# A change to a kernel

A Trainium2 kernel in raw Bass. Each change is traced through the code before it is run; then its result is given, and at the end why.

## The inputs

The reference program's inputs, by name, type and shape:

~~~text
x: float32 [6250, 256]
src: int32 [100000]
dst: int32 [100000]
L0_gnn_W1: float32 [6, 256, 256]
L0_gnn_b1: float32 [6, 256]
L0_gnn_g1: float32 [6, 256]
L0_gnn_be1: float32 [6, 256]
L0_gnn_W2: float32 [6, 256, 256]
L0_gnn_b2: float32 [6, 256]
L0_gnn_g2: float32 [6, 256]
L0_gnn_be2: float32 [6, 256]
L0_mix_kln_weight: float32 [8, 1, 32]
L0_mix_kln_bias: float32 [8, 1, 32]
L0_mix_vln_weight: float32 [8, 1, 32]
L0_mix_vln_bias: float32 [8, 1, 32]
L0_ffn_Wr: float32 [256, 8]
L0_ffn_br: float32 [8]
L0_ffn_W1: float32 [8, 256, 256]
L0_ffn_b1: float32 [8, 256]
L0_ffn_g1: float32 [8, 256]
L0_ffn_be1: float32 [8, 256]
L0_ffn_m1: float32 [8, 256]
L0_ffn_v1: float32 [8, 256]
L0_ffn_W2: float32 [8, 256, 256]
L0_ffn_b2: float32 [8, 256]
L0_ffn_g2: float32 [8, 256]
L0_ffn_be2: float32 [8, 256]
L0_ffn_m2: float32 [8, 256]
L0_ffn_v2: float32 [8, 256]
L0_ffn_Wo: float32 [8, 256, 256]
L0_ffn_bo: float32 [8, 256]
~~~

## The kernel

This version passes the check below. Parts that the changes do not touch are left out, as marked.

~~~python
from contextlib import ExitStack
import concourse.bass as bass
from concourse import mybir
ACT = mybir.ActivationFunctionType
ALU = mybir.AluOpType
AX = mybir.AxisListType
I16 = mybir.dt.int16
U16 = mybir.dt.uint16
BF16 = mybir.dt.bfloat16
FP8 = mybir.dt.float8e4
F32 = mybir.dt.float32
F32R = mybir.dt.float32r
I32 = mybir.dt.int32
N = 6250
C = 256
E = 100000
LAYERS = 6
HEADS = 8
EXPERTS = 8
NB = 49
LASTB = N - 128 * (NB - 1)
CH = 500
NCH = 13
HC = 250
NG = 4
GN = CH * NG
GW = 125
GJ = 17
NGW = GN // GW
NGU = NGW * GJ
NHC = (N - GN) // HC
NDC = (N - GN + CH - 1) // CH
NTB = 5
TILES = (NB + NTB - 1) // NTB
RING = 5
# ... lines 36 to 41 stand in the diff
NR = (NGU + 127) // 128
NWA = NWT + NR
CODES = NB * WIN
ROWS = 782
T8ROWS = E // 8 + 1 + 16 * GJ
PKLEN = 8 * (T8ROWS - 1) + 128
TAILR = (PKLEN - E) // 128
TAIL = 1750
NS_0, NS_G, NS_H = 6, 7, 3
FC = 512
NFC = 13
STEPS = NFC * EXPERTS
EC = 125
NEC = E // EC
class Lane:
    def __init__(self, sem):
        self.sem = sem
        self.n = 0
        self.code = []
        self.waited = {}
    def wait(self, *tokens):
        for t in tokens:
            if t is None:
                continue
            sem, value = t
            if self.waited.get(sem.name, 0) < value:
                self.waited[sem.name] = value
                self.code.append(lambda e, sem=sem, value=value: e.wait_ge(sem, value))
    def do(self, fn, *tokens):
        self.wait(*tokens)
# ... lines 72 to 75 left out
    def quiet(self, fn, *tokens):
        self.wait(*tokens)
        self.code.append(fn)
    def dma(self, slot, out, in_, *tokens):
        self.wait(*tokens)
# ... lines 81 to 84 left out
    def dma_words(self, slot, out, in_, *tokens):
        self.wait(*tokens)
# ... lines 87 to 90 left out
    def gather(self, slot, out, table, index, rows, *tokens):
        self.wait(*tokens)
# ... lines 93 to 98 left out
    def last(self):
        return (self.sem, self.n)
# ... lines 101 to 107 left out
def tt(q, out, a, b, op, *w):
    return q.do(lambda e: e.tensor_tensor(out, a, b, op=op), *w)
def tsc(q, out, a, s1, s2, op0, op1, *w):
    if op1 is None:
        return q.do(lambda e: e.tensor_scalar(out, a, s1, None, op0=op0), *w)
    return q.do(lambda e: e.tensor_scalar(out, a, s1, s2, op0=op0, op1=op1), *w)
# ... lines 114 to 125 left out
def add8(q, out, a, b, *w):
    return q.do(lambda e: e.tensor_tensor(out, a, b, op=ALU.add, saturate=False), *w)
def acopy8(q, out, a, *w):
    return q.do(lambda e: e.activation(out, a, ACT.Copy, saturate=False), *w)
# ... lines 130 to 133 left out
def mmd(q, out, lhsT, rhs, start, stop, *w):
    return q.do(lambda e: e.matmul(out, lhsT, rhs, start=start, stop=stop, skip_group_check=True), *w)
def tr(q, out, a, ident, *w):
    return q.do(lambda e: e.transpose(out, a, ident), *w)
def bcast(ap, axis, shape):
    return ap.unsqueeze(axis).to_broadcast(shape)
# ... lines 140 to 145 left out
def gnn_program(nc, x, src, dst, gW1, gb1, gg1, gbe1, gW2, gb2, gg2, gbe2,
# ... lines 147 to 155 left out
    pkd = dram("pkd", [PKLEN], I32)
# ... lines 157 to 159 left out
    ad = dram("ad", [NHC, 128, NB, HC], FP8)
# ... lines 161 to 165 left out
    PS = ctx.enter_context(nc.psum_tensor("PS", [128, 8, 512], F32))
    V, A, T, G, S = (Lane(sem(n)) for n in ("v_m", "a_m", "t_m", "g_m", "s_m"))
# ... lines 168 to 172 left out
    def landed(*names):
        return [(slots[k].sem, slots[k].n) for k in names if k in slots]
    def rows_of(b):
        return 128 if b < NB - 1 else LASTB
    ident = sb("ident", [128, 128], F32)
# ... lines 178 to 181 left out
    flag = sb("flag", [1, 1], I32)
    mid = ExitStack()
    gdst = sb("gdst", [128, NGU], F32, mid)
    gsrc = sb("gsrc", [128, NGU], I32, mid)
    iog = sb("iog", [128, GW], F32, mid)
    after = ExitStack()
# ... lines 188 to 190 left out
    scal = sb("scal", [128, 2, NWT * 128], BF16, mid)
# ... lines 192 to 210 left out
    prm = sb("prm", [120, C], F32, xs)
    diff = sb("diff", [128, 128], I32, xs)
    ii = sb("ii", [128, 256], I32, xs)
    ones = sb("ones", [128, 128], F32, xs)
    e1 = sb("e1", [128, NWA, 128], I32, xs)
    e2 = sb("e2", [128, NWA, 128], I32, xs)
    ti = sb("ti", [128, NWT, 128], I32, xs)
    blk = sb("blk", [128, NWT, 128], I32, xs)
# ... lines 219 to 226 left out
    iot2 = sb("iot2", [128, CODES, 2], BF16, win)
# ... lines 228 to 231 left out
    bad = sb("bad", [128, 4], F32, edg)
    mcol = sb("mcol", [128, 7], I32, edg)
    mcf = sb("mcf", [128, 7], F32, edg)
    thr = sb("thr", [128, NWA, 128], I16, edg)
    less = [sb(f"less{i}", [128, NWA, 128], BF16, edg) for i in range(2)]
# ... lines 237 to 239 left out
    w5i = sb("w5i", [128, NWA], I32, edg)
    cnt2 = sb("cnt2", [128, NWA], F32, edg)
    rowi = sb("rowi", [128, 2, NWA], I32, edg)
    rw = sb("rw", [128, 3, NR], I32, edg)
    gs = sb("gs", [128, NR, 128], F32, edg)
    lastr = sb("lastr", [128, 2, NR], F32, edg)
    off = sb("off", [128, NWA], F32, edg)
    dd = sb("dd", [128, NWA, 128], F32, edg)
    ok = sb("ok", [128, NWT, 128], F32, edg)
    code = sb("code", [128, NWT, 128], F32, edg)
    slo = sb("slo", [128, NWT, 128], F32, edg)
    key = sb("key", [128, NWT, 128], U16, edg)
    eq = [sb(f"eq{i}", [128, NWT, 128], BF16, edg) for i in range(3)]
    b23 = sb("b23", [128, 2 * NWT + NR], F32, edg)
    edg.close()
    U = sb("U", [128, RING, 500], F32R, win)
# ... lines 256 to 259 left out
    bst = sb("bst", [128, 2, N // HC, 6], F32, win)
# ... lines 261 to 265 left out
    A8 = [sb(f"A8{i}", [128, NB, HC], FP8, build) for i in range(2)]
    LB = [sb(f"LB{i}", [128, 2, 128, 2], BF16, build) for i in range(2)]
    RB = [sb(f"RB{i}", [128, 2, CODES, 2], BF16, build) for i in range(2)]
# ... lines 269 to 275 left out
    At = [sb(f"At{i}", [128, 2, NTB, HC], FP8, strm) for i in range(3)]
# ... lines 277 to 283 left out
    def mixer_memory(scope, tag):
# ... lines 285 to 288 left out
        return dict(
# ... lines 290 to 329 left out
    GP = {k: 6 * i for i, k in enumerate(("b1", "g1", "be1", "b2", "g2", "be2"))}
    FP = {k: 36 + 8 * i for i, k in enumerate(("b1", "g1", "be1", "m1", "v1", "b2", "g2", "be2", "m2", "v2"))}
# ... lines 332 to 350 left out
    thi = e1[:, :, :]
    t_thi = G.do(lambda e: e.iota(thi[:, 0:NWT, :], [[128 * WIN, NWT], [WIN, 128]], base=GN, channel_multiplier=0))
    t_thg = G.do(lambda e: e.iota(thi[:, NWT:NWA, :], [[128, NR], [1, 128]], base=0, channel_multiplier=0))
    t_w5i = G.do(lambda e: e.iota(w5i[:, 0:NWT], [[128 * WIN, NWT]], base=GN, channel_multiplier=WIN))
# ... lines 355 to 364 left out
    t_th = copy(V, thr[:, 0:NWT, :], thi[:, 0:NWT, :], t_thi)
    t = window_of(V, thi[:, NWT:NWA, :], t_thg)
    t_th = tsc(V, thr[:, NWT:NWA, :], thi[:, NWT:NWA, :], float(GW), None, ALU.mult, None, t)
    t_mcf = copy(V, mcf[:, :], mcol[:, :], t_mcol)
    t_less = [None, None]
    def count_rows(k):
        t = tsc(V, less[k % 2][:, :, :], thr[:, :, :], mcf[:, k:k + 1], None, ALU.is_gt, None, t_mcf, t_th, t_less[k % 2])
        for c in range(NWA):
            t_less[k % 2] = mmd(T, PS[:, 0, c:c + 1], less[k % 2][:, c, :], oneb[:, :], k == 0 and c == 0,
                                k == 6 and c == NWA - 1, t, t_oneb)
# ... lines 375 to 377 left out
    t_r1f = tsc(V, off[:, :], PS[:, 0, 0:NWA], 128.0, float(E - 128), ALU.mult, ALU.min, t_cnt1)
# ... lines 379 to 381 left out
    t_pkd = S.dma(slot("pkd"), pkd[0:E].rearrange("(p q) -> p q", q=800), srci[:, :], t_pk)
    t_pkd = S.dma(slot("pkd"), pkd[E:PKLEN].rearrange("(p q) -> p q", q=128), tail[:, :], t_tail)
# ... lines 384 to 386 left out
    t_w5 = tsc(V, w5i[:, NWT:NWA], rw[:, 1, :], float(GW), None, ALU.mult, None, t, t_w5i)
    t = stt(V, rw[:, 2, :], rw[:, 1, :], float(-GJ), rw[:, 0, :], ALU.mult, ALU.add, t)
    t_last = tsc(V, lastr[:, 0, :], rw[:, 2, :], float(GJ - 1), None, ALU.is_equal, None, t)
# ... lines 390 to 393 left out
    def norm_scale(g0, g1):
# ... lines 395 to 397 left out
        t_m = tt(V, st[:, b, 2], st[:, b, 2], st[:, b, 5], ALU.add, t)
        t_d2 = stt(V, tmp[:, b], tmp[:, b], 0.25, tmp[:, b], ALU.mult, ALU.mult, t_d)
        t_s = tt(V, st[:, b, 1], st[:, b, 1], st[:, b, 4], ALU.add, t_d)
        t = stt(V, va[:, b], st[:, b, 2], 1.0 / C, tmp[:, b], ALU.mult, ALU.add, t_m, t_d2)
# ... lines 402 to 410 left out
    def norm_scale_g(g0, g1):
# ... lines 412 to 414 left out
        t_m = tt(G, st[:, b, 2], st[:, b, 2], st[:, b, 5], ALU.add, t)
        t_d = tt(G, tmp[:, b], tmp[:, b], tmp[:, b], ALU.mult, t_d)
        t_m = tsc(G, st[:, b, 2], st[:, b, 2], 1.0 / C, 1e-5, ALU.mult, ALU.add, t_m)
        t_d = tsc(G, tmp[:, b], tmp[:, b], 0.25, None, ALU.mult, None, t_d)
        t = tt(G, va[:, b], st[:, b, 2], tmp[:, b], ALU.add, t_m, t_d)
# ... lines 420 to 440 left out
        e_ = min(2 * q + 2, NB)
# ... lines 442 to 451 left out
    t_ones = memset(G, ones[:, :], 1.0)
    t_id = tsc(G, ident[:, :], diff[:, :], 0.0, None, ALU.is_equal, None, t_diff)
    t_idb = copy(G, idb[:, :], ident[:, :], t_id)
    t_iog = copy(G, iog[:, :], ii[:, 0:GW], t_ii)
    for j in range(2):
        t_iot = copy(G, iot2[:, :, j], ii[:, 0:CODES], t_ii)
    for k in range(NWA):
        t_e1 = G.gather(slot("e1"), e1[:, k, :], dst.unsqueeze(1), rowi[:, 0, k:k + 1], E, t_r1, t_th)
    S.wait(t_e1)
    for g in range(5, NB // GB):
        fetch_x(g)
    for i, p in enumerate((gb1, gg1, gbe1, gb2, gg2, gbe2)):
        t_prm = S.dma(slot("prm"), prm[6 * i:6 * i + 6, :], p)
    for i, p in enumerate((fb1, fg1, fbe1, fm1, fv1, fb2, fg2, fbe2, fm2, fv2)):
        t_prm = S.dma(slot("prm"), prm[36 + 8 * i:44 + 8 * i, :], p)
    for i, p in enumerate((klw, klb, vlw, vlb)):
        t_prm = S.dma(slot("prm"), prm[116 + i:117 + i, :], p.rearrange("h o d -> o (h d)"))
# ... lines 469 to 478 left out
    t = tt(V, dd[:, :, :], e1[:, :, :], bcast(w5i[:, :], 2, [128, NWA, 128]), ALU.is_lt, t_e1, t_w5)
    t = red(V, cnt2[:, :], dd[:, :, :], ALU.add, t)
    t = tt(V, rowi[:, 1, :], off[:, :], cnt2[:, :], ALU.add, t, t_r1f)
    t_r2 = tt(V, rowi[:, 1, NWT:NWA], rowi[:, 1, NWT:NWA], rw[:, 2, :], ALU.add, t, t_rw)
    for k in range(NWA):
        t_e2 = G.gather(slot("e2"), e2[:, k, :], pkd.unsqueeze(1), rowi[:, 1, k:k + 1], PKLEN - 127, t_r2, t_pkd)
    t_gat = G.last()
# ... lines 486 to 488 left out
    t_bad = memset(V, bad[:, :], 0.0)
    t = tt(V, junk[0:125, 0:799], dsti[:, 1:800], dsti[:, 0:799], ALU.is_lt, t_dst)
    t_bad = tt(V, bad[0:124, 1:2], dnx[0:124, :], dsti[0:124, 799:800], ALU.is_lt, t_dnx, t_bad)
    for a in range(0, 799, 128):
        b = min(a + 128, 799)
        t_junk = mmd(T, PS[0:b - a, 0, 32:33], junk[0:125, a:b], oneb[0:125, :], a == 0, b == 799, t, t_oneb, t_r1f)
    for m in range(2):
        t = tr(T, PS[:, 1, 120 * m:120 * (m + 1)], prm[:, 128 * m:128 * (m + 1)], ident[0:120, 0:120], t_prm, t_id)
    t_pT = acopy(A, pT[:, :, :].rearrange("p a b -> p (a b)"), PS[:, 1, 0:240], t)
    for g in range(3, 4):
        norm_rows(g, A)
        norm_high(g)
    DD, E2 = dd[:, 0:NWT, :], e2[:, 0:NWT, :]
    t = tsc(V, e1[:, :, :], e2[:, :, :], 8191, None, ALU.bitwise_and, None, t_e2)
    t_dda = tt(V, dd[:, :, :], e1[:, :, :], bcast(w5i[:, :], 2, [128, NWA, 128]), ALU.subtract, t)
    t = tsc(V, ti[:, :, :], E2, 13, 127, ALU.logical_shift_right, ALU.bitwise_and, t_e2)
    t_slo = copy(V, slo[:, :, :], ti[:, :, :], t)
    t_blk = tsc(V, blk[:, :, :], E2, 20, None, ALU.logical_shift_right, None, t_e2)
    t_e2s = tsc(V, e2[:, :, :], e2[:, :, :], 13, None, ALU.logical_shift_right, None, t, t_blk)
    t_code = stt(V, code[:, :, :], DD, float(NB), blk[:, :, :], ALU.mult, ALU.add, t_dda, t_blk)
    t_gs = copy(V, gs[:, :, :], e2[:, NWT:NWA, :], t_e2s)
    for g in range(4, NB // GB):
        norm_rows(g, G)
    ev, turns = [None, None], [0]
    def turn_out(what, tw, to, n_):
        for a in range(0, n_, 256):
            j = turns[0]
            b = min(a + 256, n_)
            for k in range(a, b, 128):
                r = min(128, b - k)
                t = tr(T, PS[:, 2 + j % 2, k - a:k - a + r], what[0:r, k // 128, :], ident[0:r, 0:r], tw, t_id, ev[j % 2])
            ev[j % 2] = acopy(A, to[:, a:b], PS[:, 2 + j % 2, 0:b - a], t)
# ... lines 521 to 526 stand in the diff
    t = tsc(V, ok[:, :, :], DD, -1.0, 6.0, ALU.max, ALU.min, t_dda)
    t_key = stt(V, key[:, :, :], e2[:, 0:NWT, :], 8.0, ok[:, :, :], ALU.mult, ALU.add, t, t_e2s)
    t_eq = [None] * 3
    for j in range(1, 11):
        i = j % 3
        t = tt(V, eq[i][:, :, 0:128 - j], key[:, :, j:128], key[:, :, 0:128 - j], ALU.is_equal, t_key, t_eq[i])
        for bank, a, b in ((4, 0, 4), (5, 4, NWT)):
            t_eq[i] = mmd(T, PS[:, bank, 0:128 * (b - a)].rearrange("p (w q) -> p w q", q=128)[:, :, 0:128 - j], idb[:, :],
                          eq[i][:, a:b, 0:128 - j], j == 1, j == 10, t, t_idb)
# ... lines 536 to 541 stand in the diff
    t = tsc(V, b23[:, NWT:2 * NWT], b23[:, NWT:2 * NWT], 4.0, None, ALU.is_ge, None, t)
# ... lines 543 to 553 stand in the diff
    for q in range(EARLY // 2):
        first_h(q, G)
    t_low = G.last()
    put_rows(G, "xlo", 1, hlo, 0, EARLY, t_low)
    t_early = landed("xhi", "xlo")
    def keep_rows(S):
        slot("xnd").n = 0
        for a, b in ((0, 3), (3, 5), (5, 7)):
            rows_out(S, "xnd", xnd, XN, GB * a, GB * b, x_tok["xn", b - 1], x_tok["xn", a])
        return landed("xnd")
# ... lines 564 to 570 stand in the diff
        t1c, t1r, kbr = mem["t1c"], mem["t1r"], mem["kbr"]
        use = {}
        tok = {}
        def start():
            for i in range(2):
                tok["ones"] = memset(V, th[i][:, :, 128:129], 1.0, *ready)
        def sums_fetch(b):
            u, r = b % 2, rows_of(b)
            tok["x", b] = S.dma(slot(f"xq{tag}{u}"), xq[u][0:r, :], xnd[128 * b:128 * b + r, :], use.get(("x", u)), *ready)
        def sums_a(b):
            u, r = b % 2, rows_of(b)
            xh = xq[u][0:r, :].rearrange("p (h d) -> p h d", d=32)
            full = [r, HEADS, 32]
            m_, v_, s_, q_ = (hm[0:r, i, :] for i in range(4))
            t = red(V, m_, xh, ALU.add, tok["x", b], V.last())
            t = tsc(V, m_, m_, 1.0 / 32.0, None, ALU.mult, None, t)
            t = use["x", u] = tt(V, xc[0:r, :, :], xh, bcast(m_, 2, full), ALU.subtract, t)
            tok["sq"] = act(A, sq[0:r, :, :], xc[0:r, :, :], ACT.Square, 0.0, 1.0, t, tok.get("v"))
        def sums_v(b):
            u, r = b % 2, rows_of(b)
            m_, v_, s_, q_ = (hm[0:r, i, :] for i in range(4))
            t = tok["v"] = red(V, v_, sq[0:r, :, :], ALU.add, tok["sq"])
            t = tsc(V, v_, v_, 1.0 / 31.0, None, ALU.mult, None, t)
            t2 = tsc(V, s_, half[0:r, 0:HEADS], -1.0, None, ALU.mult, None, t)
            tok["root"] = tt(G, s_, v_, s_, ALU.pow, t2)
        def sums_c(b):
            u, r = b % 2, rows_of(b)
            v_, s_, q_ = (hm[0:r, i, :] for i in range(1, 4))
# ... lines 599 to 604 left out
        def sums_t(b):
            u, r = b % 2, rows_of(b)
            t, q_ = tok["q"], hm[0:r, 3, :]
            tok["t", b] = tt(V, th[u][0:r, :, 0:128].rearrange("p m (h d) -> p m h d", d=32),
                             xc[0:r, :, :].rearrange("p (m h) d -> p m h d", h=4),
                             bcast(q_.rearrange("p (m h) -> p m h", h=4), 3, [r, 2, 4, 32]), ALU.mult, t, use.get(("t", u)))
        def sums_b(b, start_, stop_):
            u, r = b % 2, rows_of(b)
            for m in range(2):
                use["t", u] = mmd(T, PS[:, bank, 129 * m:129 * m + 129], th[u][0:r, m, 0:128], th[u][0:r, m, 0:129],
                                  start_ and m == 0, stop_ and m == 1, tok["t", b], tok["ones"])
# ... lines 616 to 625 left out
        def products_fetch():
# ... lines 627 to 631 left out
            for i, p in enumerate((vlw, vlb)):
                S.dma(slot("mix" + tag), vwb[:, i, :, :].rearrange("p a b -> p (a b)"),
                      bcast(p.rearrange("h o d -> (h o d)"), 0, [128, C]), *w)
            tok["par"] = S.dma(slot("mix" + tag), kbr.rearrange("p a b -> p (a b)"), klb.rearrange("h o d -> o (h d)"))
        def products():
            vw, vb = vwb[:, 0, :, :], vwb[:, 1, :, :]
            for m in range(2):
                t_r = tr(T, PS[0:1, bank, 128 * m:128 * (m + 1)], t1c[:, m:m + 1], ident[:, :], tok["T2"])
            t = tt(V, t1r, PS[0:1, bank, 0:256].rearrange("p (m d) -> p m d", m=2), vw[0:1, :, :], ALU.mult, t_r, tok["par"])
            t = stt(V, t1r, vb[0:1, :, :], float(N), t1r, ALU.mult, ALU.add, t)
            for m in range(2):
                t_rk = mmd(T, PS[:, bank, 256 + 128 * m:256 + 128 * (m + 1)], kbr[:, m, :], t1r[:, m, :], True, True, t)
            for m in range(2):
# ... lines 645 to 649 left out
                tok["KV"] = tt(V, k_, k_, ident[:, :], ALU.add, t)
# ... lines 651 to 656 left out
        def out_fetch_p(b):
            u, r = b % 2, rows_of(b)
            tok["p", b] = S.dma(slot(f"xp{tag}{u}"), xp[u][0:r, :, :],
                                x[128 * b:128 * b + r, :].rearrange("p (m d) -> p m d", m=2), tok["KV"],
                                *landed(f"pd{tag}{u}"))
        def out_a(b):
            u, r = b % 2, rows_of(b)
            for m in range(2):
                t = tr(T, PS[:, bank, 128 * m:128 * m + r], xq[u][0:r, 128 * m:128 * (m + 1)], ident[0:r, 0:r],
# ... lines 666 to 670 left out
        def out_b(b):
            u, r = b % 2, rows_of(b)
            for m in range(2):
                t = mmd(T, PS[0:r, bank, 128 * m:128 * (m + 1)], xnT[u][:, m, 0:r], KV[:, m, :], True, True, tok["xnT", b],
# ... lines 675 to 679 left out
        return dict(start=start, sums_fetch=sums_fetch, sums_a=sums_a, sums_v=sums_v, sums_t=sums_t, sums_c=sums_c, sums_b=sums_b, keep=keep, products_fetch=products_fetch,
                    products=products, out_fetch_x=out_fetch_x, out_fetch_p=out_fetch_p, out_a=out_a, out_b=out_b)
    def expert_weights(V, A, S, st_, hi, lo, tag, *ready):
        use = [None, None]
        def piece(e_, j):
            w = (fW1, fW2, fWo)[j]
            t = S.dma(slot("fst" + tag), st_[:, :, :], w[e_].rearrange("(k p) m -> p k m", p=128), use[0], *ready)
            def split():
                t1 = acopy(A, hi[:, :, :], st_[:, :, :], t, use[1], *ready)
                t2 = use[0] = tt(V, lo[:, :, :], st_[:, :, :], hi[:, :, :].bitcast(F32), ALU.subtract, t1, use[1])
                S.dma(slot("fsw" + tag), whd[e_, j], hi[:, :, :].bitcast(F32), t1)
                use[1] = S.dma(slot("fsw" + tag), wld[e_, j], lo[:, :, :].bitcast(F32), t2)
            return split
        return piece
    def short_windows():
        V, A, T, G, S = (Lane(sem(n)) for n in ("v_w", "a_w", "t_w", "g_w", "s_w"))
        for q in (V, A, T, G, S):
            q.wait(*pro_end)
        w_use = [None]
        w_tok = [None]
        w_dma = [None]
        def fetch_weights(w):
            w_dma[0] = S.dma(slot("wst"), wst[:, :, :], w.rearrange("(k p) m -> p k m", p=128), w_tok[0])
        def split_weights():
            high_weights()
            low_weights()
        def high_weights():
            w_tok[0] = acopy(A, Wh[:, :, :], wst[:, :, :], w_dma[0], w_use[0])
        def low_weights():
            t = w_tok[0]
# ... lines 710 to 751 stand in the diff
        ring_n = [0]
        agg_free = [None, None]
        def cast(view, nb, n, eng, *tw):
            u = ring_n[0] % RING
            ring_n[0] += 1
            dst_ = U[:, u, 0:nb * n]
            if len(view.shape) == 4:
                dst_ = dst_.rearrange("p (b h d) -> p b h d", b=nb, d=HC)
            else:
                dst_ = dst_.rearrange("p (b d) -> p b d", b=nb)
            return u, (acopy if eng is A else copy)(eng, dst_, view, *tw, ring_free[u])
        def sums_at(ch):
            if ch["l"] == 0:
                return PS[:, ch["bank"], 0:2 * HC].rearrange("p (m n) -> p m n", m=2)[:, :, 0:ch["n"]]
            return PS[:, ch["bank"]:ch["bank"] + 2, 0:ch["n"]]
        def products(u, t, blocks, ch, first, last):
            n, to = ch["n"], sums_at(ch)
            for k, b in enumerate(blocks):
                rhs = U[:, u, k * n:(k + 1) * n]
                for m in range(2):
                    for i, h in enumerate((hhi, hlo)):
                        start_ = first and k == 0 and i == 0 and (m == 0 or ch["l"] > 0)
                        end_ = k == len(blocks) - 1 and i == 1
                        tok = (mmd if end_ and m == 1 else mm)(
                            T, to[:, m, :], h[:, b, 128 * m:128 * (m + 1)], rhs, start_,
                            last and end_, t, h_tok[b], agg_free[ch["i"] % 2])
            ring_free[u] = tok
            return tok
        def split3(to, m, xa, xb, n, halves, *w):
            for k in range(2):
                for j, (l_, r_) in enumerate(((Wh, xa), (Wl, xa), (Wh, xb))):
                    t = (mmd if k == 1 and j == 2 else mm)(
# ... lines 784 to 788 left out
        def mlp1_high(ch):
            n = ch["n"]
            ch["x"] = zsH, zsH[:, :, HC:2 * HC] if ch["l"] == 0 else zsL
            ch["in"] = ZT[:, :, ch["d0"]:ch["d0"] + n] if ch["bank"] is None else sums_at(ch)
# ... lines 793 to 801 left out
        def mlp1_out(ch, m):
            return PS[:, 4, HC * m:HC * m + ch["n"]] if ch["l"] == 0 else PS[:, 4 + m, 0:ch["n"]]
# ... lines 804 to 811 left out
        def mlp1_bias(ch):
            n, d0, b = ch["n"], ch["d0"], GP["b1"] + ch["l"]
            ch["z"] = [act(A, ZT[:, m, d0:d0 + n], mlp1_out(ch, m), ACT.Identity, pT[:, m, b:b + 1], 1.0, ch["z1"][m], ch["zs"],
                           *ch["tail"]) for m in range(2)]
            mlp_free[:] = ch["z"]
        def mlp1_stats(ch):
            n, d0 = ch["n"], ch["d0"]
            for m in range(2):
                ch["st"] = V.do(lambda e, m=m: e.bn_stats(bst[:, m, ch["i"], :], ZT[:, m, d0:d0 + n]), ch["z"][m])
        mlp1 = [mlp1_high, mlp1_low, mlp1_products, mlp1_bias, mlp1_stats]
        gat = {2: None, 5: None, 6: None}
        gat.update(mm=[None] * NS_H, bank=None, zt=None, self_=None, zw=None, turn=[None, None])
        def gather_layer(l, table, *ready):
# ... lines 825 to 832 left out
            def fetch(u):
                if u < NGU:
                    g = u % ns
                    to = hs[g][:, :, :].rearrange("p a c -> p (a c)").bitcast(F32) if l == 0 else Gr[:, g, :]
                    row_tok[u] = G.gather(slot(f"gat{g}"), to, xhl if l == 0 else hd, gsrc[:, u:u + 1], N,
                                          (mm_tok if l == 0 else split_tok).get(u - ns), *ready)
            def split(u):
                if u < NGU:
                    g, s_ = u % ns, u % NS_H
                    t_mm = mm_tok.get(u - NS_H)
                    split_tok[u] = tsc(V, oh[s_], iog[:, :], gdst[:, u:u + 1], None, ALU.is_equal, None, t_mm, *ready)
# ... lines 844 to 859 left out
            def product(u):
# ... lines 861 to 863 left out
                gat["mm"][u % NS_H] = mm_tok[u] = t = mmd(T, PS[0:GW, bank, 0:2 * C], oh[u % NS_H], rows, j == 0, j == GJ - 1,
# ... lines 865 to 870 left out
            def turn_w(w):
                bank = banks[w % 2]
                for m in range(2):
                    t = tr(T, PS[:, bank, GW * m:GW * (m + 1)], zw[:, 128 * m:128 * (m + 1)], ident[0:GW, 0:GW], gat["sum"])
# ... lines 875 to 879 left out
                if w % per == per - 1:
                    i = w // per
                    groups.append(dict(d0=GW * per * i, n=GW * per, i=(NHC if l == 0 else NDC) + i, l=l, bank=None, agg=gat["bank"],
# ... lines 883 to 888 left out
        def bn(nch, gi, bi, oS, oB, beside, *w):
# ... lines 890 to 894 left out
            t_m = tsc(V, bmv[:, :, 0], bmv[:, :, 0], -1.0, None, ALU.mult, None, t)
# ... lines 896 to 901 left out
            for m in range(2):
                t_b = stt(V, oB[:, m:m + 1], oS[:, m:m + 1], bmv[:, m, 0:1], pT[:, m, bi:bi + 1], ALU.mult, ALU.add, t, t_m)
# ... lines 904 to 964 left out
        for l in range(LAYERS):
            relu_tok = {}
            def relu(g):
                a, b = (256 * g, 256 * g + 256) if g < 2 else (512 * (g - 1), min(512 * g, N))
                if a < N:
                    for m in range(2):
                        relu_tok[g] = act(A, ZT[:, m, a:b], ZT[:, m, a:b], ACT.Relu, bnB[:, m:m + 1], bnS[:, m:m + 1], t_bn2)
            def turn(q):
                bank = 6 + q % 2
                e_ = min(2 * q + 2, NB)
                r = 128 if e_ < NB else LASTB
                nb = e_ - 2 * q
                for k in range(nb):
                    for m in range(2):
                        a = 128 * (2 * q + k)
                        t = tr(T, PS[0:r, bank, 256 * k + 128 * m:256 * k + 128 * (m + 1)], ZT[:, m, a:a + r], ident[:, :],
                               relu_tok[q if q < 2 else q // 2 + 1], bank_free[bank])
                view = PS[0:r, bank, 0:256 * nb].rearrange("p (b c) -> p b c", b=nb)
                t = acopy(A, hhi[0:r, 2 * q:e_, :], view, t)
                t = tt(V, hlo[0:r, 2 * q:e_, :], view, hhi[0:r, 2 * q:e_, :].bitcast(F32), ALU.subtract, t)
                bank_free[bank] = t
                for k in range(2 * q, e_):
                    h_tok[k] = t
                rows = Gr[0:r, 2 * (q % 2):2 * (q % 2) + nb, :]
                t = tt(G, rows, hhi[0:r, 2 * q:e_, :].bitcast(F32), hlo[0:r, 2 * q:e_, :].bitcast(F32), ALU.add, t,
                       gat["turn"][q % 2], *strm_ready)
                to = hd[256 * q:256 * q + r * nb, :]
                gat["turn"][q % 2] = S.dma(slot(f"hw{q % 2}"), to.rearrange("(b p) c -> p b c", b=nb), rows, t)
# ... lines 993 to 1002 stand in the diff
                build_end(0)
                a8_dma = [None, None]
                a8_up = [[None, None], [None, None]]
                split_weights()
                fetch_weights(gW2[0])
            else:
                chunks = [dict(d0=GN + CH * i, n=min(CH, N - GN - CH * i)) for i in range(NDC)]
                if l == 1:
                    mix[0] = mixer(V, A, T, G, S, mixw, 7, "w", *strm_ready, *t_xnd)
                if l <= 4:
                    side = mixer_pieces(l)
                else:
                    piece[0] = expert_weights(V, A, S, fst, fsh, fsl, "w", V.last(), A.last(), *landed("pdw0", "pdw1", "xqw0", "xqw1"))
                    side = weight_pieces()
                    aff_steps = []
                    side += [lambda: None, lambda: aff_steps.extend(affine(V, G, V.last(), *landed("fsww")))]
                    side += [lambda: aff_steps.pop(0)()] * 4
            n_side, n_unit = len(side), 0
            n_units = NB * (NDC - 2)
            units = []
            for i, ch in enumerate(chunks):
                ch.update(i=i, bank=(2 if l else 1) * (i % 2), l=l, tail=())
                step = 2 if l == 0 else 1
                mine = [list(range(b, min(b + step, NB))) for b in range(0, NB, step)]
                units += [dict(ch=ch, k=k, blocks=b, first=k == 0, last=k == len(mine) - 1) for k, b in enumerate(mine)]
            def cast_unit(w):
                ch, k, blocks = w["ch"], w["k"], w["blocks"]
                i, n, b0, nb = ch["i"], ch["n"], blocks[0], len(blocks)
                if l == 0:
                    on_act = k % 2 == 1
                    w["u"], w["t"] = cast(A8[i % 2][:, b0:b0 + nb, :], nb, n, A if on_act else V, a8_tok[i])
                    a8_up[i % 2][on_act] = w["t"]
                    return
                nh = n // HC
# ... lines 1037 to 1040 left out
                view = At[s_][:, 0:nh, o:o + nb, :].rearrange("p h b d -> p b h d") if nh > 1 else At[s_][:, 0, o:o + nb, :]
                w["u"], w["t"] = cast(view, nb, n, V if i == 0 or k % (3 if l < 3 else 2) == 0 else A, tile["t"])
                at_use[s_].append(w["t"])
            tiles = [dict(ch=ch, b0=b0, slot=j % 3) for j, (ch, b0) in enumerate((c_, b_) for c_ in chunks for b_ in range(0, NB, NTB))]
            def fetch_tile(j):
                if j < len(tiles):
# ... lines 1047 to 1049 left out
                    for h in range(ch["n"] // HC):
                        tile["t"] = S.dma(slot(f"at{s_}"), At[s_][:, h, 0:tb, :], ad[(ch["d0"] - GN) // HC + h, :, b0:b0 + tb, :],
# ... lines 1052 to 1066 left out
            if l == 0:
                g_from, g_to = 30, 25 * (NHC - TAIL // HC + 1) + 4
# ... lines 1069 to 1071 left out
            for idx in range(len(units) + LEAD):
# ... lines 1073 to 1084 left out
                if l == 0 and i + 1 < NHC and k <= BUILD_STEPS:
                    for j in range(25):
                        if 25 * k <= j * BUILD_STEPS < 25 * (k + 1):
                            build_step(i + 1, j)
                    if k == BUILD_STEPS:
                        build_end(i + 1)
                        a8_free[i % 2] = [a8_dma[i % 2], *a8_up[i % 2]]
# ... lines 1092 to 1094 left out
                if n == g_from:
                    g_steps, groups = gather_layer(l, *((xnd, h_tok[NB - 1], *t_xnd, *landed("xhi", "xlo")) if l == 0 else
                                                        (hd, *landed("hw0", "hw1"), *strm_ready)))
                    g_all = len(g_steps)
                while g_steps and (g_all - len(g_steps)) * (g_to - g_from) < g_all * (n - g_from + 1):
# ... lines 1100 to 1103 left out
                if l > 0 and i > 0:
                    n_unit += 1
                    while side and k not in (0, 1, at_k, at_k + 1) and (n_side - len(side)) * n_units < n_side * n_unit:
                        side.pop(0)()
                if prev is not None:
                    if k == 0 and l == 0:
                        A.wait(*t_xnd)
                    if k == 7 and l == 0 and prev["d0"] + HC > N - TAIL:
# ... lines 1112 to 1124 left out
            if l == LAYERS - 1:
                fetch_small(S, T.last(), *landed("fsww"))
# ... lines 1127 to 1138 left out
            if l == 0:
                ad_done = landed("ad0", "ad1")
                strm_ready = [V.last(), A.last(), T.last(), *ad_done]
                at_use = [strm_ready for _ in range(3)]
            n_st = NHC + 2 * NG if l == 0 else NDC + NG
# ... lines 1144 to 1149 left out
            bk_free = [[*mlp_free, gat["bank"]], [bank_free[6], bank_free[7], gat["bank"], V.last()],
                       agg_free if l == 0 else [agg_free[0]], [agg_free[1], gat["bank"], bank_free[3]]]
# ... lines 1152 to 1154 left out
            def second_prep(c):
                d0, n = second[c]
                xa, xb = bufs[c % 3]
                t = [act(A, ZT[:, m, d0:d0 + n], ZT[:, m, d0:d0 + n], ACT.Relu, b1B[:, m:m + 1], b1S[:, m:m + 1], t_bn1)
                     for m in range(2)]
                if c == 0:
                    two[c] = []
                    for m in range(2):
                        t_h = copy(V, xa[:, m, 0:n], ZT[:, m, d0:d0 + n], t[m], *buf_free[c])
                        two[c].append(tt(V, xb[:, m, 0:n], ZT[:, m, d0:d0 + n], xa[:, m, 0:n].bitcast(F32), ALU.subtract, t_h,
# ... lines 1165 to 1167 left out
                t = copy(V, xa[:, :, 0:n], ZT[:, :, d0:d0 + n], t, *buf_free[c % 3])
                two[c] = [tt(q, xb[:, m, 0:n], ZT[:, m, d0:d0 + n], xa[:, m, 0:n].bitcast(F32), ALU.subtract, t,
                             *buf_free[c % 3]) for m, q in ((0, V), (1, G))]
            second = [(0, HC)] + [(d0, CH) for d0 in range(HC, N - CH, CH)] + [(N - 2 * HC, HC), (N - HC, HC)]
# ... lines 1172 to 1174 left out
            for c in range(n2):
                d0, n = second[c]
# ... lines 1177 to 1180 left out
                tm = [split3(PS[:, banks[p] + m, 0:n], m, xa, xb, n, two[c], w_tok[0], *bk_free[p]) for m in range(2)]
                buf_free[c % 3] = [tm[1]]
                bk_free[p] = []
                for m in range(2):
                    o = ZT[:, m, d0:d0 + n]
                    t = act(A, o, PS[:, banks[p] + m, 0:n], ACT.Identity, pT[:, m, GP["b2"] + l:GP["b2"] + l + 1], 1.0, tm[m], *two[c])
                    bk_free[p].append(t)
                    t_st = V.do(lambda e, m=m, c=c, o=o: e.bn_stats(bst[:, m, c, :], o), t)
                if l == LAYERS - 1:
                    S.dma(slot(f"z2w{min(c, 3)}"), z2d[:, :, d0:d0 + n].rearrange("m p n -> p m n"), ZT[:, :, d0:d0 + n], t)
                    if c in (2, 3):
                        load(S, ck[c - 2], V.last(), *landed("z2w0", "z2w1", *["z2w2"] * (c - 2)))
            if l == LAYERS - 1:
                fetch_experts(S, range(EXPERTS // 2, EXPERTS))
            w_use[0] = zs_free[0] = tm[1]
            ring_free[0:4] = [tm[1]] * 4
            at_use = [[*buf_free[2], *a] for a in at_use]
            mlp_free = [A.last(), A.last()]
            bank_free = {3: None, 6: A.last(), 7: A.last()}
            agg_free = [A.last(), A.last()]
            keep_busy(T, 10, *bk_free[2])
            if l + 1 < LAYERS:
                high_weights()
            t_bn2 = bn(n2, GP["g2"] + l, GP["be2"] + l, bnS, bnB, low_weights if l + 1 < LAYERS else lambda: None, t_st)
        end = [V.last(), A.last(), T.last(), G.last()] + landed("z2w0", "z2w1", "z2w2", "z2w3", "wst", "ad0", "ad1", "at0", "at1", "at2", "fsww", "pdw0", "pdw1", "hw0", "hw1", "zw")
        for q in (V, A, T, G, S):
            q.wait(*end)
        return V, A, T, G, S
# ... lines 1209 to 1215 stand in the diff
        for b in range(NB):
            M["sums_fetch"](b)
            M["sums_a"](b)
            M["sums_v"](b)
            M["sums_c"](b)
            M["sums_t"](b)
            M["sums_b"](b, b == 0, b == NB - 1)
        M["keep"](True)
        M["products_fetch"]()
        M["products"]()
        for b in range(NB):
            M["out_fetch_x"](b)
            M["out_fetch_p"](b)
            M["out_a"](b)
            M["out_b"](b)
        piece = expert_weights(V, A, S, f_st, f_hi, f_lo, "s")
        for e_ in range(EXPERTS):
            for j in range(3):
                piece(e_, j)()
        t_si = S.dma(slot("si"), si[:, :], src.rearrange("(p q) -> p q", q=NEC))
        t_si = S.dma(slot("si"), di[:, :], dst.rearrange("(p q) -> p q", q=NEC))
        t = G.do(lambda e: e.iota(lmi[:, :], [[1, EC]], base=0, channel_multiplier=-1))
        t2 = G.do(lambda e: e.iota(tri[:, :], [[0, 1]], base=N, channel_multiplier=1))
        t_lm = tsc(V, lm[:, :], lmi[:, :], 0.0, None, ALU.is_lt, None, t)
        t_trf = copy(V, trf[:, :], tri[:, :], t2)
        for b in range(NB):
            r = rows_of(b)
            t_hd = S.dma(slot("hd"), hd[128 * b:128 * b + r, :], XN[0:r, b, :])
        t_ready = [t_si, t_lm, t_trf]
        def emit_edges(l, t_hd):
            S.dma(slot("zd"), zd[N:N + 128, :], hd[0:128, :], t_hd)
            t_zd = S.dma(slot("zd"), zd[0:N, :], hd)
            for q in (V, T, G):
                q.wait(t_zd, t_hd, *t_ready)
# ... lines 1250 to 1268 left out
            def pe(e):
                with e.Fori(0, NEC):
                    e.wait_ge(qs["pe"], 1)
                    e.sem_clear(qs["pe"])
                    e.transpose(PS[0:EC, 0, 0:EC], cf[:, 0:1].to_broadcast([EC, EC]), ident[0:EC, 0:EC]).then_inc(qs["tr"], 1)
                    e.wait_ge(qs["S"], 1)
                    e.sem_clear(qs["S"])
# ... lines 1276 to 1278 left out
            def dve(e):
# ... lines 1280 to 1283 left out
                with e.Fori(0, NEC) as i:
# ... lines 1285 to 1291 left out
                    step(e.tensor_scalar(SM[:, :], PS[0:EC, 0, 0:EC], cf[:, 0:1], None, op0=ALU.is_equal), 4)
                    e.sem_inc(qs["S"], 1)
# ... lines 1294 to 1312 left out
        def mlp(Wt, bias, src_of, store):
            for c in range(NCH):
                n = min(CH, N - CH * c)
                rhs, tw = src_of(c, n)
                for m in range(2):
                    for k in range(2):
                        t = mmd(T, PS[:, 4 + m, 0:n], Wt[:, k, 128 * m:128 * (m + 1)], rhs[:, k, 0:n], k == 0, k == 1,
# ... lines 1320 to 1332 left out
        for l in range(LAYERS):
            for i, w in enumerate((gW1, gW2)):
                t_W = S.dma(slot("W_s"), W[i][:, :, :], w[l].rearrange("(k p) m -> p k m", p=128), T.last())
            t_z = emit_edges(l, t_hd)
            def from_zd(c, n):
                for m0 in range(0, n, 128):
                    r = min(128, n - m0)
                    t = S.dma(slot("zb"), zb[0:r, :], zd[CH * c + m0:CH * c + m0 + r, :], t_z, T.last())
                    for m in range(2):
                        t_t = tr(T, PS[:, 2, 128 * m:128 * m + r], zb[0:r, 128 * m:128 * (m + 1)], ident[0:r, 0:r], t, A.last())
                    acopy(A, zt[:, :, m0:m0 + r], PS[:, 2, 0:256].rearrange("p (m n) -> p m n", m=2)[:, :, 0:r], t_t)
                return zt, A.last()
            T.wait(t_W)
# ... lines 1346 to 1358 left out
            if l < LAYERS - 1:
                for b in range(NB):
# ... lines 1361 to 1364 left out
                    for m in range(2):
                        t2 = tr(T, PS[0:r, 3, 128 * m:128 * (m + 1)], zt[:, m, 0:r], ident[:, :], t)
# ... lines 1367 to 1370 left out
        fetch_small(S, V.last(), A.last(), T.last(), *landed("fsws", "z2d", "zd", "hd", "zb", "W_s", "pds0", "pds1"))
# ... lines 1372 to 1375 left out
        for q in (V, A, T, G, S):
            q.wait(*end)
# ... lines 1378 to 1390 left out
    sb("gap", [128, (2 * NGU + GW + 128 * NWT + 2 * N + GW) - (14 * FC + 13 * C + 8 * EXPERTS + 288) + 8], F32, ffn)
# ... lines 1392 to 1413 left out
    for c in range(NFC):
        n0 = max(0, FC * c - FC // 2)
        n = min(N, FC * c + FC // 2) - n0
        ck.append(dict(c=c, u=c % 2, n0=n0, n=n, blocks=[(k, 128 * k, min(128, n - 128 * k)) for k in range((n + 127) // 128)]))
    def affine(V, G, *ready):
        pieces = []
        for s, (b, g_, be, m_, v_) in enumerate((("b1", "g1", "be1", "m1", "v1"), ("b2", "g2", "be2", "m2", "v2"))):
# ... lines 1421 to 1435 left out
    use = {}
# ... lines 1437 to 1452 left out
    def fetch_small(S, *ready):
        S.dma(slot("wr"), wrs[:, :, :], fWr.rearrange("(k p) m -> p k m", p=128), *ready)
        S.dma(slot("br"), br_b[:, :], bcast(fbr, 0, [128, EXPERTS]))
# ... lines 1456 to 1458 left out
        for e_ in which:
# ... lines 1460 to 1464 left out
    V, A, T, G, S = (Lane(sem(n)) for n in ("v_f", "a_f", "t_f", "g_f", "s_f"))
    t_w = [landed(f"we{e_}")[0] for e_ in range(EXPERTS)]
    t_wrs, t_br = landed("wr", "br")
# ... lines 1468 to 1479 left out
    def split3(bank, wa, wb, xa, xb, m, n, *w):
        for k in range(2):
            for i, (l_, r_) in enumerate(((wa, xa), (wb, xa), (wa, xb))):
                t = (mmd if k == 1 and i == 2 else mm)(
# ... lines 1484 to 1490 left out
    def prep1(d, half_):
        u = d["u"]
        for k, o, r in d["blocks"][2 * half_:2 * half_ + 2]:
            bk = 6 + k % 2
            for m in range(2):
                t = tr(T, PS[0:r, bk, 128 * m:128 * (m + 1)], zc[u][:, m, o:o + r], ident[:, :], d["bn"], t_df, use.get(bk))
            use["zc", u] = t
            t = tt(V, acc[u][0:r, k, :], PS[0:r, bk, 0:C], ptc[u][0:r, k, :], ALU.add, t, d["p"], *landed(f"out{u}"))
# ... lines 1499 to 1508 left out
    def prep3(d):
        u, n = d["u"], d["n"]
        for m in range(2):
            for k, o, r in d["blocks"]:
                t = tr(T, PS[:, 6 + m, o:o + r], xl[0:r, k, 128 * m:128 * (m + 1)], ident[0:r, 0:r], d["xl"], use.get(6 + m))
# ... lines 1514 to 1516 left out
    def prep4(d):
        u, n = d["u"], d["n"]
        for q in range(2):
            mm(T, PS[0:16, 6, 0:n], wr2[:, q, :], xh[u][:, q, 0:n], q == 0, False, d["x"], aff["wr"], use.get(6))
            t = (mmd if q else mm)(T, PS[0:EXPERTS, 6, 0:n], wr2[:, q, 0:EXPERTS], xo[u][:, q, 0:n], False, q == 1)
        d["lg"] = use[6] = copy(V, lg[:, 0:n], PS[0:16, 6, 0:n], t, use.get("lg"))
    def prep5(d):
        u, nb = d["u"], len(d["blocks"])
        w_, mx_ = sw[u][:, 0:nb, :], mx[:, 0:nb]
        full = [128, nb, EXPERTS]
        for k, o, r in d["blocks"]:
            t = use["lg"] = tr(T, PS[0:r, 7, 16 * k:16 * k + 16], lg[:, o:o + r], ident[0:16, 0:16], d["lg"], use.get(7))
        parts = PS[:, 7, 0:16 * nb].rearrange("p (k j e) -> p k j e", j=2, e=EXPERTS)
        t = tt(V, w_, parts[:, :, 0, :], bcast(br_b[:, :], 1, full), ALU.add, t, t_br, use.get(("sw", u)))
        t = use[7] = tt(V, w_, parts[:, :, 1, :], w_, ALU.add, t)
        t = red(V, mx_, w_, ALU.max, t)
        t = tt(V, w_, w_, bcast(mx_, 2, full), ALU.subtract, t)
# ... lines 1534 to 1536 left out
        d["sw"] = tt(V, w_, w_, bcast(mx_, 2, full), ALU.mult, t)
# ... lines 1538 to 1540 left out
    def prep6(d):
        for k, o, r in d["blocks"]:
            t2 = tr(T, PS[0:72, 7, 128 * k:128 * k + r], swp[0:r, k, :].bitcast(F32), ident[0:r, 0:r], d["swp"], use.get(7))
# ... lines 1544 to 1546 left out
    def prep7(d):
        u = d["u"]
        for k, o, r in d["blocks"]:
            bk, h_ = 6 + k // 2, 256 * (k % 2)
            t = use["swT"] = mmd(T, PS[0:r, bk, h_:h_ + C], swT[:, k, 0:r], bo3[:, :], True, True, d["swT"], aff["bo"], use.get(bk))
# ... lines 1552 to 1556 left out
        d, e_ = ck[g // EXPERTS], g % EXPERTS
# ... lines 1558 to 1568 left out
        d, e_ = ck[g // EXPERTS], g % EXPERTS
# ... lines 1570 to 1576 left out
    def last_mm(g):
        d, e_ = ck[g // EXPERTS], g % EXPERTS
        u, v = d["u"], g % 2
        for k, o, r in d["blocks"]:
            bk, h_ = 4 + k // 2, 256 * (k % 2)
            for q in range(2):
                for i, (l_, r_) in enumerate(((hh[1][v], wh), (hh[1][v], wl), (hl[1][v], wh))):
                    t = (mmd if q == 1 and i == 2 else mm)(
# ... lines 1585 to 1589 left out
        d, e_ = ck[g // EXPERTS], g % EXPERTS
# ... lines 1591 to 1607 left out
        c, e_ = divmod(g, EXPERTS)
# ... lines 1609 to 1629 left out
    S.wait(*landed("out0", "out1"))
    experts = [V, A, T, G, S]
    with nc.Block() as block:
        def engine(i):
            def program(e):
                common[i].run(e)
                e.wait_ge(*t_flag)
                short = e.value_load(flag[0:1, 0:1], min_val=0, max_val=1)
# ... lines 1638 to 1653 left out
def kernel(**inputs):
# ... lines 1655 to 1664 left out
    for i, (shape, dtype) in enumerate(_OUTS):
# ... lines 1666 to 1671 left out
~~~

## The check

Each version is built for the chip and then run in the instruction-level simulator with its race detector on. The run must end, and the outputs must be finite and agree with the reference within bounds. A version can fail by a data race, a semaphore race, a deadlock, NaN or inf, wrong values, a read of memory that it has not written, or a refusal by the build. The simulator fills memory that was never written with NaN and refuses most reads of bytes that still belong to an earlier tile. The race detector takes semaphore waits and drains, with what follows from them, as order. Queue order serves between TensorE's matmuls and transposes, except in the row-tile case below; on another engine it does not order a compute instruction's write after an earlier compute instruction's read, whatever the distance. It also counts as data races, when nothing orders them, two engines on one PSUM bank and 32-partition quadrant, reads included; two matmuls from different row tiles of one tiling mode into one bank and quadrant; and two Pool instructions in which different Q7 cores both read or both write the same 16 partitions, the cores being counted from each operand's start partition. A wait on an engine's compute instruction covers its earlier compute instructions. Most reads of SBUF or PSUM bytes last written under another tensor's name are refused, padding included.

## Change 1, to the kernel above

~~~diff
--- before.py
+++ after.py
@@ -36,6 +36,7 @@
 LEAD = 4
 BUILD_STEPS = 20
 EARLY = 26
+BUILT = 12
 MLP_AT = (0, 1, 4, 7, 9)
 WIN = 5
 NWT = -((GN - N) // (128 * WIN))
@@ -521,6 +522,45 @@
             turns[0] += 1
     turn_out(slo, t_slo, scal[:, 0, :], 128 * NWT)
     turn_out(code, t_code, scal[:, 1, :], 128 * NWT)
+    t_scal = A.last()
+    lr_tok = [None, None]
+    lr_free = [None, None]
+    a8_free = [[], []]
+    a8_tok = {}
+    pair_tok = {}
+    build_free = dict.fromkeys(range(8))
+    def builders(V, A, T):
+        def one_hots(i, g):
+            u = (13 * i + g) % 2
+            w0, np_ = 50 * i + 4 * g, min(2, 25 - 2 * g)
+            for x_, (dst_, width) in enumerate(((LB[u], 128), (RB[u], CODES))):
+                full = [128, np_, width, 2]
+                what = scal[:, x_, w0:w0 + 2 * np_].rearrange("p (g x) -> p g x", x=2)
+                lr_tok[u] = tt(V, dst_[:, 0:np_, :, :], bcast(iot2[:, 0:width, :], 1, full), bcast(what, 2, full),
+                               ALU.is_equal, lr_free[u], t_scal, t_iot)
+        def build_pair(i, j):
+            u = (13 * i + j // 2) % 2
+            bank = (6, 7, 3)[(25 * i + j) % 3] if i else (6, 7, 1, 2, 3)[j % 5]
+            for x_ in range(2):
+                t_m = mmd(T, PS[:, bank, CODES * x_:CODES * (x_ + 1)], LB[u][:, j % 2, :, x_], RB[u][:, j % 2, :, x_],
+                          True, True, lr_tok[u], build_free[bank])
+            lr_free[u] = t_m
+            view = A8[i % 2][:, :, 10 * j:10 * j + 10].rearrange("p b (x d) -> p x b d", x=2)
+            pair_tok[i] = build_free[bank] = acopy8(
+                A, view, PS[:, bank, 0:2 * CODES].rearrange("p (x d b) -> p x b d", x=2, b=NB), t_m, *a8_free[i % 2])
+        def build_step(i, j):
+            if j % 2 == 0 and (j < 24 or i + 1 < NHC):
+                one_hots(*((i, j // 2 + 1) if j < 24 else (i + 1, 0)))
+            build_pair(i, j)
+        def build_end(i):
+            d = d0 = GN + HC * i
+            while d < d0 + HC:
+                e_ = min(d0 + HC, (d // 128 + 1) * 128)
+                seg = A8[i % 2][:, d // 128, d - d0:e_ - d0]
+                t = add8(V, seg, seg, ident[:, d % 128:d % 128 + e_ - d], pair_tok[i])
+                d = e_
+            a8_tok[i] = t
+        return one_hots, build_step, build_end
     t_b2 = tsc(V, b23[:, 0:NWT], dd[:, 0:NWT, 127], float(WIN), None, ALU.is_lt, None, t_dda)
     t = tsc(V, lastr[:, 1, :], dd[:, NWT:NWA, 127], float(GW), None, ALU.is_lt, None, t_dda)
     t_b1 = tt(V, b23[:, 2 * NWT:2 * NWT + NR], lastr[:, 0, :], lastr[:, 1, :], ALU.mult, t, t_last)
@@ -536,6 +576,11 @@
     for g in range(4, NB // GB):
         norm_high(g)
     t_hi = A.last()
+    turn_out(gs, t_gs, gsrc, NGU)
+    turn_out(dd[:, NWT:NWA, :], t_dda, gdst, NGU)
+    pro_end = [V.last(), A.last(), T.last(), t_gat] + landed("pkd", "e1", "e2", "prm")
+    one_hots, build_step, build_end = builders(V, A, T)
+    one_hots(0, 0)
     for bank, a, b in ((4, 0, 4), (5, 4, NWT)):
         t = red(V, b23[:, NWT + a:NWT + b], PS[:, bank, 0:128 * (b - a)].rearrange("p (w q) -> p w q", q=128)[:, :, 0:127],
                 ALU.add, t_eq[10 % 3])
@@ -543,11 +588,12 @@
     t_bad = copy(V, bad[:, 0:1], PS[:, 0, 32:33], t_junk, t_bad)
     t = red(V, bad[:, 2:3], b23[:, :], ALU.add, t, t_b2, t_b1, t_bad)
     t = red(V, bad[:, 3:4], bad[:, 0:3], ALU.add, t)
-    t = mmd(T, PS[0:1, 0, 16:17], bad[:, 3:4], ones[:, 0:1], True, True, t, t_r2, t_ones)
-    turn_out(gs, t_gs, gsrc, NGU)
-    turn_out(dd[:, NWT:NWA, :], t_dda, gdst, NGU)
-    t_act2 = A.last()
-    t_flag = tsc(V, flag[:, :], PS[0:1, 0, 16:17], 0.0, None, ALU.is_equal, None, t)
+    for j in range(BUILT):
+        build_step(0, j)
+        if j == 1:
+            t = mmd(T, PS[0:1, 0, 16:17], bad[:, 3:4], ones[:, 0:1], True, True, t, t_r2, t_ones)
+        if j == 4:
+            t_flag = tsc(V, flag[:, :], PS[0:1, 0, 16:17], 0.0, None, ALU.is_equal, None, t)
     S.wait(t_e2)
     for a, b in ((0, 3), (3, 5), (5, 7)):
         put_rows(S, "xhi", 0, hhi, GB * a, GB * b, x_tok["hi", b - 1])
@@ -564,7 +610,7 @@
     def keep_busy(T, n, *w):
         for _ in range(n):
             mm(T, PS[:, 0, 0:128], ident[:, :], ident[:, :], True, True, *w)
-    pro_end = [V.last(), t_act2, T.last(), t_gat] + landed("pkd", "e1", "e2", "prm")
+    all_end = [V.last(), A.last(), T.last(), t_low]
     common = [V, A, T, G, S]
     def mixer(V, A, T, G, S, mem, bank, tag, *ready):
         xq, xc, sq, th, hm, bm, vwb, KV = (mem[k] for k in ("xq", "xc", "sq", "th", "hm", "bm", "vwb", "KV"))
@@ -710,42 +756,8 @@
             w_tok[0] = tt(V, Wl[:, :, :], wst[:, :, :], Wh[:, :, :].bitcast(F32), ALU.subtract, t, w_use[0])
         fetch_weights(gW1[0])
         t_xnd = keep_rows(S)
-        bank_free = dict.fromkeys(range(8))
-        lr_tok = [None, None]
-        lr_free = [None, None]
-        a8_free = [[], []]
-        a8_tok = {}
-        pair_tok = {}
-        def one_hots(i, g):
-            u = (13 * i + g) % 2
-            w0, np_ = 50 * i + 4 * g, min(2, 25 - 2 * g)
-            for x_, (dst_, width) in enumerate(((LB[u], 128), (RB[u], CODES))):
-                full = [128, np_, width, 2]
-                what = scal[:, x_, w0:w0 + 2 * np_].rearrange("p (g x) -> p g x", x=2)
-                lr_tok[u] = tt(V, dst_[:, 0:np_, :, :], bcast(iot2[:, 0:width, :], 1, full), bcast(what, 2, full),
-                               ALU.is_equal, lr_free[u])
-        def build_pair(i, j):
-            u = (13 * i + j // 2) % 2
-            bank = (6, 7, 3)[(25 * i + j) % 3] if i else (6, 7, 0, 1, 2, 3)[j % 6]
-            for x_ in range(2):
-                t_m = mmd(T, PS[:, bank, CODES * x_:CODES * (x_ + 1)], LB[u][:, j % 2, :, x_], RB[u][:, j % 2, :, x_],
-                          True, True, lr_tok[u], bank_free[bank])
-            lr_free[u] = t_m
-            view = A8[i % 2][:, :, 10 * j:10 * j + 10].rearrange("p b (x d) -> p x b d", x=2)
-            pair_tok[i] = bank_free[bank] = acopy8(
-                A, view, PS[:, bank, 0:2 * CODES].rearrange("p (x d b) -> p x b d", x=2, b=NB), t_m, *a8_free[i % 2])
-        def build_step(i, j):
-            if j % 2 == 0 and (j < 24 or i + 1 < NHC):
-                one_hots(*((i, j // 2 + 1) if j < 24 else (i + 1, 0)))
-            build_pair(i, j)
-        def build_end(i):
-            d = d0 = GN + HC * i
-            while d < d0 + HC:
-                e_ = min(d0 + HC, (d // 128 + 1) * 128)
-                seg = A8[i % 2][:, d // 128, d - d0:e_ - d0]
-                t = add8(V, seg, seg, ident[:, d % 128:d % 128 + e_ - d], pair_tok[i])
-                d = e_
-            a8_tok[i] = t
+        bank_free = build_free
+        one_hots, build_step, build_end = builders(V, A, T)
         def keep_counts(i, b0, b1):
             a8_dma[i % 2] = S.dma(slot(f"ad{i % 2}"), ad[i, :, b0:b1, :], A8[i % 2][:, b0:b1, :], a8_tok[i])
         ring_free = [None] * RING
@@ -993,10 +1005,9 @@
             side = []
             if l == 0:
                 chunks = [dict(d0=GN + HC * i, n=HC) for i in range(NHC)]
-                one_hots(0, 0)
-                for j in range(25):
+                for j in range(BUILT, 25):
                     build_step(0, j)
-                    if j == 0:
+                    if j == BUILT:
                         for q in range(EARLY // 2, NB // 2 + 1):
                             first_h(q, G)
                         put_rows(G, "xlo", 1, hlo, EARLY, NB, h_tok[NB - 1])
@@ -1209,7 +1220,7 @@
     def any_graph():
         V, A, T, G, S = (Lane(sem(n)) for n in ("v_s", "a_s", "t_s", "g_s", "s_s"))
         for q in (V, A, T, G, S):
-            q.wait(*pro_end, t_hi, t_low, *t_early)
+            q.wait(*pro_end, *all_end, *t_early)
         qs = {k: sem("q_" + k) for k in ("pool", "pe", "tr", "S", "mm", "z", "go", "rows", "old", "gat0", "zat0", "sct0", "gat1", "zat1", "sct1")}
         M = mixer(V, A, T, G, S, mem, 6, "s", *keep_rows(S))
         M["start"]()
~~~

### Trace

1. The diff, hunk by hunk.
 - H1: adds `BUILT = 12`.
 - H2: hoists the build state and `builders(V, A, T)` into the common part. `one_hots` also waits `t_scal, t_iot`. The bank cycle for i = 0 becomes `(6, 7, 1, 2, 3)[j % 5]`, guarded by `build_free`.
 - H3: moves `turn_out(gs...)` and `turn_out(dd...)` (PSUM banks 2/3, targets `gsrc`, `gdst`) ahead of the b23 reductions, moves `pro_end` there, and adds `one_hots(0, 0)` on LB[0]/RB[0].
 - H4: runs `build_step(0, j)` for j = 0..11 in the common part, with the bad-count matmul at j = 1 and `t_flag` at j = 4 (bank 0).
 - H5: adds `all_end`.
 - H6: deletes the local builders; `bank_free = build_free`, and `builders` is called with the new lanes.
 - H7: the loop becomes `range(BUILT, 25)`.
 - H8: `any_graph` waits `*all_end`.

2. Constants. NWT = ceil(4250/640) = 7, NGU = 16*17 = 272, NR = 3, NWA = 10, CODES = 245. Two products fill 490 fp32 words, inside one 512-word bank. LB holds `np_` = 2 pairs; j = 0, 1 use group 0, and j = 10, 11 use group 5. At j = 10, `one_hots(0, 6)` is emitted, so j = 12 in the branch finds group 6 in slot u = 0 and emits group 7 in slot 1. No group is missed or repeated.

3. Operand readiness. Is `scal` written before `one_hots(0, 0)` reads it? `turn_out(slo...)` and `turn_out(code...)` fill it on A, and `t_scal = A.last()` follows both; `one_hots` waits it. For `iot2`, `t_iot` is the last of two G copies and the wait covers both. `ident` in `add8` is read only in `build_end`, inside the branch. Closed.

4. Semaphores across the branch. The tokens in `lr_tok`, `lr_free`, `build_free` and `pair_tok` belong to v_m, t_m and a_m. The branch lanes start with empty `waited`, so they emit real waits on those semaphores, whose values only grow. For j = 12, bank (6,7,1,2,3)[2] = 1 waits the A copy of j = 7. Closed.

5. The narrower `pro_end`. Its `V.last()` is now taken before the b23 and bad work. Can a branch DMA into `wst` overtake that work? Every engine runs `e.wait_ge(*t_flag)` before branching. `t_flag` is a V instruction after the b23 and bad reductions, and it waits the matmul that reads `bad`. What is left on common V is one-hots. Closed for those tensors. The fallback branch waits `all_end` as well.

6. SBUF reuse. A8[0] sits in space that `edg.close()` gave back, after U. Lines 256-259 and 261-265 are left out, so exact offsets cannot be formed. T's reads of slo, code, gs and dd precede the build matmuls on T's queue, and V's reads of dd, ok and key precede `one_hots(0, 0)`, which matmul 0 waits. Only b23 is still in use, by V after `one_hots(0, 0)`; whether A8[0] or the LB/RB slots reach it depends on the omitted lines. Left open.

7. PSUM banks 0, 4 and 5. The new cycle drops bank 0, which holds the bad count at column 32 and the flag sum at column 16. The eq reductions read banks 4 and 5, which no build pair uses. The flag matmul waits `t`, which follows V's copy of column 32. Closed.

8. PSUM banks 2 and 3, by turn count. `turn_out` uses bank `2 + j % 2` with j = `turns[0]`.
 - slo: 896 columns in steps of 256, turns 0-3. code: turns 4-7.
 - gs: 272 columns, turn 8 (bank 2) and turn 9 (bank 3).
 - dd: turn 10 (bank 2, 256 columns) and turn 11 (bank 3, 16 columns).
 Each transpose waits `ev[j % 2]`, so turn 10 waits A's copy of turn 8, and turn 11 waits A's copy of turn 9. The A copies of turns 10 and 11, `acopy(A, to[:, a:b], PS[:, 2 + j % 2, 0:b - a], t)`, are left only in `ev`, which nothing later reads.

9. Who next writes bank 2? Pair j = 3: `mmd(T, PS[:, bank, ...], ..., lr_tok[u], build_free[bank])` with bank = 2. `build_free = dict.fromkeys(range(8))`, so `build_free[2]` is None. u = (3 // 2) % 2 = 1, and `lr_tok[1]` is V's `one_hots(0, 1)`, emitted at j = 0. Could that V token carry A's turn-10 copy along with it?
 - `one_hots(0, 1)` waits `lr_free[1]` = None, `t_scal` (A after turn 7) and `t_iot` (G).
 - V work before it: b23 reductions waiting `t_eq` (T), a copy waiting `t_junk` (T), and chains on V tokens.
 None waits an A instruction later than turn 7.

10. T's own waits between turn 11 and j = 3. Pairs 0, 1 and 2 take banks 6, 7 and 1 with `build_free` None; pair 2 uses `lr_tok[0]` from `one_hots(0, 2)`, which waits `lr_free[0]`, a T token. The matmul at j = 1 waits `t` (V), `t_r2` (V) and `t_ones` (G). The newest A value T has waited is turn 9's copy. The first later A wait on T is at j = 5, where `build_free[6]` is A's copy of pair 0. That copy follows turns 10 and 11 on A, but it arrives after j = 3 and j = 4.

11. So A's read of PS bank 2, columns 0-255 (turn 10), and T's write of columns 0-489 at j = 3 have no order. The same holds for A's read of bank 3, columns 0-15 (turn 11), and the write at j = 4. The Trainium skill's page on PSUM says that a TensorE write and a ScalarE read on one bank and quadrant at once raise a collision and can return wrong data, and that the hardware does not arbitrate. Here the bytes overlap too, so a late copy would put one-hot products into `gdst`.

12. What ordered this before? Builds ran in branch lanes after `q.wait(*pro_end)` with `t_act2 = A.last()` taken after both turn-outs. T in the common part waits no such token, and `pro_end` is only a list there. The lines from the turn-outs to the build loop are all printed, so no hidden wait sits between.

13. Bank 1 at j = 2: A's pT copy precedes turn 9's copy on A, which T has waited. Closed. Banks 6 and 7: no printed common use is outstanding.

14. Weighing. The missing A-to-T edge on banks 2 and 3 is present on every schedule, because the detector follows waits and not timing. The b23 overlap is only possible. The copies may well finish early enough for values to come out right, but the unordered pair remains. The forecast is a data race, first at the matmul of pair 3 against A's turn-10 copy.

Verdict before the run: it fails with a data race (chance of passing: 6 in 100).

### Result

The version failed with a data race.

~~~text
PsumBankConflict: PSUM bank conflict (core 0): PE WRITE(PS) and the earlier Activation READ(PS) both use PSUM bank 2, partitions 0-31, and nothing orders them: the earlier instruction is Activation instruction #47 and engine PE is only synchronized with Activation instructions through #46.
Prior Instruction I-18931 : ACT Activation wait:S[t_m]>=118 out=[dt.float32@gdst_set:[[272, 128], [1, 256]]] in=[dt.float32@PS_set+1024:[[4096, 128], [1, 256]], 0, 1, 0] func=ActivationFunctionType.Copy  update:S[a_m]++1
Current Instruction I-33077 :  PE Matmult out=[dt.float32@PS_set+1024:[[4096, 128], [1, 245]]] in=[dt.bfloat16@RB1_set+490:[[980, 128], [2, 245]], dt.bfloat16@LB1_set+256:[[512, 128], [2, 128]]] start_tensor_calc=True stop_tensor_calc=True tile_size=(128, 128) tile_position=(0, 0)  update:S[t_m]++1
~~~

## Trying a fix

Steps 8 to 11 found this: Activation #47 is turn 10's copy into gdst, and PE, synchronized through #46, writes bank 2 for pair 3. The first one-hots need both ev tokens, covering bank 3 too. Placing them after the b23 sums also closes step 6's open overlap.

~~~diff
--- before.py
+++ after.py
@@ -581,5 +581,4 @@
     pro_end = [V.last(), A.last(), T.last(), t_gat] + landed("pkd", "e1", "e2", "prm")
     one_hots, build_step, build_end = builders(V, A, T)
-    one_hots(0, 0)
     for bank, a, b in ((4, 0, 4), (5, 4, NWT)):
         t = red(V, b23[:, NWT + a:NWT + b], PS[:, bank, 0:128 * (b - a)].rearrange("p (w q) -> p w q", q=128)[:, :, 0:127],
@@ -589,4 +588,6 @@
     t = red(V, bad[:, 2:3], b23[:, :], ALU.add, t, t_b2, t_b1, t_bad)
     t = red(V, bad[:, 3:4], bad[:, 0:3], ALU.add, t)
+    V.wait(*ev)
+    one_hots(0, 0)
     for j in range(BUILT):
         build_step(0, j)
~~~

Every build matmul follows one_hots(0, 0), which now follows the copies of turns 10 and 11, so banks 2 and 3 are free by then. The V wait closes no cycle: those copies need only V work emitted earlier. Pair copies into A8[0] now also follow the b23 and bad sums. What remains is a hidden overlap in the left-out allocations or a left-out use of banks 6 and 7. Chance of passing: 84 in 100.

The patched version passed the check.

The run confirms that the order suffices in the simulator; the patched version was not run on a chip. It cures the race but over-orders. "The first one-hots need both ev tokens" is false: they touch no PSUM, and for the reported banks only the matmuls of pairs 3 and 4 need them, and seeding `build_free[2]` and `build_free[3]` would order those banks. Overlap with the `b23` sums is given up. The move does order the `b23` reads before the first one-hots, wherever the tensors lie; whether they overlap rests on left-out lines and was not tested alone.

## Why change 1 failed

The deciding rule is in the message and in the Trainium skill's page on PSUM: two engines on one bank and quadrant need a semaphore, and the chip does not arbitrate. Before the change every branch lane waited `pro_end`, which held `t_act2 = A.last()` taken after both turn-outs. A run of the failing version on the chip could go wrong: an overlap raises `PSUM_COLLISION`, and an early write would corrupt `gdst`. How often the timing allows it is not run.

The trace in hindsight. The forecast of a data race was right, and the missing order found in steps 8 to 11 decided it. One statement in step 6 is false: "Only b23 is still in use". `bad` lies in `edg` too; V still writes and reads it after `one_hots(0, 0)`, and TensorE reads `bad[:, 3:4]` at j = 1. TensorE's turn reads of `gs` and `dd` also had no order before V's write of LB[0] and RB[0]; queue order on TensorE covers only its own matmuls. Step 8 is wrong that the copies of turns 10 and 11 are left only in `ev`: the new `pro_end` takes `A.last()` after both turn-outs, so it holds turn 11's token, but only the branch lanes wait it. Step 10 is wrong that pair 2 uses `lr_tok[0]` from `one_hots(0, 2)`: its u is 1, so it uses `lr_tok[1]` from `one_hots(0, 1)`, which brings no later A wait either. These slips did not touch the forecast. The patched version puts the `b23` and `bad` sums and both turn reads ahead of the first one-hots, so its pass does not tell whether `b23`, `gs` or `dd` overlapped the build tensors. TensorE's read of `bad` at j = 1 still has no order before V's first one-hots or ACT's copies of pairs 0 and 1, and no race showed there. Step 11 also named bank 3 at j = 4; the patched version orders it through `V.wait(*ev)`.

To carry over. When work is hoisted ahead of a join such as `pro_end`, list each PSUM bank the hoisted code reads or writes, find the last accesses to that bank by other engines in the code now in front of it, and check that a wait on each, direct or through another engine, stands before the first use, above all where the bank's guard token is None.
